# A change to a kernel

A Trainium2 kernel in raw Bass. Each change is traced through the code before it is run; then its result is given, and at the end why.

## The inputs

From the reference program:

~~~python
kernel_name = 'mk_adaln_d2_jaxref_r8_f7e1dc'
~~~

The reference program's inputs, by name, type and shape:

~~~text
L0_attn_hidden_states: float32 [2, 1024, 256]
L0_attn_in_proj_w: float32 [1024, 256]
L0_attn_conv_w: float32 [512, 4]
L0_attn_conv_b: float32 [512]
L0_attn_x_proj_w: float32 [48, 512]
L0_attn_dt_proj_w: float32 [512, 16]
L0_attn_dt_proj_b: float32 [512]
L0_attn_A_log: float32 [512, 16]
L0_attn_D: float32 [512]
L0_attn_out_proj_w: float32 [256, 512]
L0_ffn_router_w: float32 [8, 256]
L0_ffn_gate_w: float32 [8, 688, 256]
L0_ffn_up_w: float32 [8, 688, 256]
L0_ffn_down_w: float32 [8, 256, 688]
L0_c: float32 [2, 256]
L0_wmod: float32 [256, 1536]
L1_attn_Wq: float32 [3, 256, 256]
L1_attn_Wk: float32 [3, 256, 256]
L1_attn_Wv: float32 [3, 256, 256]
L1_attn_fc_w: float32 [256, 256]
L1_attn_fc_b: float32 [256]
L1_ffn_norm1_w: float32 [256]
L1_ffn_norm2_w: float32 [256]
L1_ffn_wq: float32 [256, 2048]
L1_ffn_wk: float32 [256, 512]
L1_ffn_wv: float32 [256, 512]
L1_ffn_wo: float32 [2048, 256]
L1_ffn_gate_w: float32 [256, 8]
L1_ffn_w1: float32 [8, 256, 512]
L1_ffn_w3: float32 [8, 256, 512]
L1_ffn_w2: float32 [8, 512, 256]
L1_c: float32 [2, 256]
L1_wmod: float32 [256, 1536]
~~~

## The kernel

This version passes the check below. Parts that the changes do not touch are left out, as marked.

~~~python
from contextlib import ExitStack, contextmanager
import numpy as np
import concourse.bass as bass
from concourse import mybir
P = 128
F32 = mybir.dt.float32
BF16 = mybir.dt.bfloat16
F32R = mybir.dt.float32r
I32 = mybir.dt.int32
U32 = mybir.dt.uint32
ALU = mybir.AluOpType
ACT = mybir.ActivationFunctionType
AX_X = mybir.AxisListType.X
B, L, D = 2, 1024, 256
NT = B * L // P
TB = L // P
KC = D // P
EPS = 1e-5
DI, NS, DTR, DC = 512, 16, 16, 4
CD = DI // P
# ... lines 21 to 25 left out
SA, CA, GA, SB, CB, GB = range(6)
class Own:
    def __init__(self, eng, sem):
        self.eng, self.sem, self.base, self.n = eng, sem, 0, 0
    def mark(self, ins):
        ins.then_inc(self.sem, 1)
        self.n += 1
    def wait(self):
        self.eng.wait_ge(self.sem, self.base + self.n)
# ... lines 35 to 49 left out
def flat(ap):
    return ap.rearrange("p a b -> p (a b)")
def dve_rstd(dve, own, src, nrm, g, turn, rms, landed=None):
    st, mean, var, sd, rstd, t = nrm
# ... lines 54 to 75 left out
    st, mean, var, sd, rstd, t = nrm
# ... lines 77 to 81 left out
def over(ap, n):
    p, d = ap.shape
    return ap.rearrange("p (a d) -> p a d", a=1).to_broadcast([p, n, d])
def modvec(mod, b, which):
    return mod[:, ds(b), ds(which * D, D)].rearrange("p a d -> p (a d)")
def modulation(nc, g, c_in, wmod, c_next, wmod_next, hidden, ident_in):
    ctx = ExitStack()
    with ctx:
        sb = lambda n, s, d=F32: ctx.enter_context(nc.sbuf_tensor(f"m_{n}", s, d))
        def sem(n):
            s = ctx.enter_context(nc.semaphore(f"m_{n}"))
            g.spent.append(s)
            return s
# ... lines 95 to 98 left out
        s_mm, s_raw, s_own, s_row, s_rowed, s_fit, s_kept = (sem(n) for n in ("mm", "raw", "own", "row", "rowed", "fit", "kept"))
        mod, ps = g.mod, g.ps
# ... lines 101 to 168 left out
def mamba(nc, g, w_in, conv_w, conv_b, xproj, dtw, dtb, a_log, dskip, w_out):
    ctx = ExitStack()
    with ctx:
        sb = lambda n, s, d=F32: ctx.enter_context(nc.sbuf_tensor(f"mb_{n}", s, d))
        x, mod, ps, ident, nrm = g.x, g.mod, g.ps, g.ident, g.nrm
        def sem(n):
            s = ctx.enter_context(nc.semaphore(f"mb_{n}"))
            g.spent.append(s)
            return s
        st, mean, var, sd, rstd, t_unused = nrm
        BK = B * CD
        NIT = BK * NS
        bb, dg = sb("bb", [P, NS, L]), sb("dg", [P, NS, L])
        ud = sb("ud", [P, 2, 2, L])
# ... lines 183 to 212 stand in the diff
        s_cout = sem("cout")
        s_zero, s_zfill, s_dgout, s_relu = sem("zero"), sem("zfill"), sem("dgout"), sem("relu")
        s_ud, s_xz, s_gout = [sem("ud0"), sem("ud1")], sem("xz"), sem("gout")
        s_bb, s_dgin = [sem(f"bb{q}") for q in range(NS // 2)], [sem(f"dgin{q}") for q in range(NS // 2)]
        s_da, s_dbx, s_h, s_tp, s_ht, s_y = sem("da"), sem("dbx"), sem("h"), sem("tp"), sem("ht"), sem("y")
        s_skip, s_gated, s_gin, s_op, s_res = sem("skip"), sem("gated"), sem("gin"), sem("op"), sem("res")
# ... lines 219 to 226 stand in the diff
            loads = [(cw[:, :, :], conv_w.rearrange("(k p) n -> p k n", p=P)), (cb[:, :], conv_b), (db[:, :], dtb),
                     (dsk[:, :], dskip), (am[:, :, :], a_log.rearrange("(k p) n -> p k n", p=P)),
                     (wx, xproj.rearrange("(k p) n -> p k n", p=P)), (wdt, dtw)]
            for dst, src in loads:
# ... lines 231 to 280 stand in the diff
                if kk > 0:
                    sp.wait_ge(s_gated, kk)
                    sp.dma_start(d_g[kk - 1], xz[:, 0, :]).then_inc(s_gout, 16)
                    sp.wait_ge(s_gout, 16 * kk)
                sp.dma_start(xz[:, 0, :], d_xa[kk]).then_inc(s_xz, 16)
                sp.dma_start(xz[:, 1, :], d_z[kk]).then_inc(s_xz, 16)
            def load_rows(b, q):
                if b > 0:
                    sp.wait_ge(s_dbx, (b * CD - 1) * NS + 2 * q + 2)
                with nc.allow_non_contiguous_dma(reason="one row for all partitions"):
# ... lines 291 to 324 stand in the diff
                        load_diag(1, q - 1)
                    load_ud(kk + 1)
                    load_diag(1, NS // 2 - 1)
                elif kk + 1 < BK:
# ... lines 329 to 335 left out
                    sp.dma_start(gt[b][k], d_g[b * CD + k]).then_inc(s_gin, 16)
            sp.wait_ge(s_gin, 16 * BK)
# ... lines 338 to 400 stand in the diff
                for half in range(2):
                    cut = slice(half * 512, (half + 1) * 512)
                    dve.scalar_tensor_tensor(xz[:, 0, cut], xz[:, 0, cut], dsk[:, kk % CD:kk % CD + 1], ps[:, 6 + half, :],
                                             ALU.mult, ALU.add).then_inc(s_skip, 1)
            for at in range(NIT):
# ... lines 406 to 411 stand in the diff
                if n == 1 and kk > 0:
                    skip(kk - 1)
            skip(BK - 1)
            dve.wait_ge(s_skip, 2 * BK)
            dve.tensor_tensor(xz[:, 0, :], xz[:, 0, :], xz[:, 1, :], ALU.mult).then_inc(s_gated, 1)
            dve.wait_ge(s_tp, 2 * NIT)
            for j in range(NT):
                dve.wait_ge(s_op, j + 1)
                if j >= 2:
                    dve.wait_ge(s_res, j - 1)
                own(dve.tensor_tensor(tmp[:, j % 2, :], ps[:, j % 8, 0:D], mod[:, j // TB, GA * D:(GA + 1) * D], ALU.mult))
                dve.tensor_tensor(x[:, j, :], x[:, j, :], tmp[:, j % 2, :], ALU.add).then_inc(s_res, 1)
        @block.scalar
        def _(act):
            act.wait_ge(s_in, 16 * 7)
# ... lines 427 to 512 stand in the diff
            decay(0)
            decay(1)
            for at in range(NIT):
                for half in range(2):
                    act.wait_ge(s_tp, 2 * at + half + 1)
                    if at >= 2:
                        act.wait_ge(s_y, at - 1)
                    act.activation(hts[:, at % 2, half * 512:(half + 1) * 512], ps[:, 4 + half, :], ACT.Copy).then_inc(s_ht, 1)
                if at + 2 < NIT:
                    decay(at + 2)
# ... lines 523 to 538 stand in the diff
                    pool.wait_ge(s_h, at - 1)
                pool.tensor_tensor(dbx[:, at % 2, :], ud[:, kk % 2, 0, :], bb[:, n, :], ALU.mult).then_inc(s_dbx, 1)
                if n == 3 and kk > 0:
                    pool.wait_ge(s_skip, 2 * kk)
# ... lines 543 to 615 stand in the diff
                    if at >= 1:
                        pe.wait_ge(s_ht, 2 * (at - 1) + half + 1)
                    for q in range(4):
                        c = (4 * half + q) * P
                        tr = pe.transpose(ps[:, 4 + half, q * P:(q + 1) * P], h[:, at % 2, c:c + P], ident[:, :])
# ... lines 621 to 630 stand in the diff
                        pe.wait_ge(s_skip, 2 * kk - 1 + half)
                    for q in range(4):
                        c = (4 * half + q) * P
                        mm = pe.matmul(ps[:, 6 + half, q * P:(q + 1) * P], hts[:, at % 2, c:c + P], dg[:, n, c:c + P],
                                       start=(n == 0 and q == 0), stop=(n == NS - 1), skip_group_check=True)
                mm.then_inc(s_y, 1)
# ... lines 637 to 651 left out
class Carve:
    def __init__(self, ap):
        self.ap, self.at = ap, 0
    def __call__(self, shape, dtype=F32):
# ... lines 656 to 658 left out
        words = n // 2 if dtype == BF16 else n
# ... lines 660 to 667 left out
def spread(ap, n):
    p, d = ap.shape
    return ap.rearrange("p (d a) -> p d a", a=1).to_broadcast([p, d, n])
# ... lines 671 to 675 left out
def moe(nc, g, layer, F, router, gate_w, up_w, down_w, hs=None, norm_w=None, out=None, ahead=()):
    ctx = ExitStack()
    with ctx:
        sb = lambda n, s, d=F32: ctx.enter_context(nc.sbuf_tensor(f"e{layer}_{n}", s, d))
        sem = lambda n: g.moe_sems[n]
        x, mod, ps, ident = g.x, g.mod, g.ps, g.ident
# ... lines 682 to 684 left out
        NF = len(FCH)
        FULL = F // P
        HALF = NF // 2
        S = SLOT_TILES
        W = D + EXP
        RING = 4
        NG = NT // 4
# ... lines 692 to 694 left out
        xn = g.raw[:, 0:NT * W].rearrange("p (a b) -> p a b", a=NT)
# ... lines 696 to 706 left out
        xT, hT = c([2, KC * P]), c([2, NF * P])
# ... lines 708 to 715 left out
        cmpt, idv, id1, pad = c([S, EXP - 1]), c([2, S]), c([S]), c([S])
# ... lines 717 to 732 left out
        modT = sb("modT", [P, 4 * KC]) if hs is None else None
        nwb = sb("nwb", [P, D]) if norm_w is not None else None
        res = scr.rearrange("p (a b) -> p a b", a=NT)
        rows = nc.dram_tensor(f"e{layer}_rows", [ROWS + P, W], F32, kind="Internal").ap()
        acc = nc.dram_tensor(f"e{layer}_acc", [ROWS + P, D], F32, kind="Internal").ap()
        s_in, s_acc, s_rows, s_pad = sem("in"), sem("acc"), sem("rows"), sem("pad")
        s_w = [sem(f"w{e}") for e in range(EXP)]
        s_own, s_nrm, s_xn, s_wt = sem("own"), sem("nrm"), sem("xn"), sem("wt")
        s_cols, s_modT, s_res = sem("cols"), sem("modT"), sem("res")
        s_tr, s_xT, s_lg, s_lgT, s_bt = sem("tr"), sem("xT"), sem("lg"), sem("lgT"), sem("bt")
# ... lines 743 to 746 left out
        s_thp, s_hts, s_y, s_ys, s_end = sem("thp"), sem("hts"), sem("y"), sem("ys"), sem("end")
# ... lines 748 to 751 left out
        def _(sp):
# ... lines 753 to 772 left out
            with nc.allow_non_contiguous_dma(reason="8 weights of a token"):
                sp.dma_start(rows[0:ROWS, D:W].rearrange("(j p) d -> p j d", p=P), xn[:, :, D:W]).then_inc(s_rows, 16)
            sp.dma_start(rows[ROWS:ROWS + P, :], xn[:, 0, :]).then_inc(s_rows, 16)
            for e in range(2, EXP):
                if e == 3:
# ... lines 778 to 784 stand in the diff
                sp.dma_start(dst, src).then_inc(landed, 16)
            sp.wait_ge(s_add, 16 * S)
            if out is not None:
                sp.dma_start(out, acc[0:ROWS, :]).then_inc(s_end, 16)
# ... lines 789 to 801 stand in the diff
                pool.indirect_dma_start(xin[:, i % RING, :], None, rows[:, :],
# ... lines 803 to 817 left out
        def _(act):
# ... lines 819 to 822 left out
            for r in range(NG):
# ... lines 824 to 828 left out
                for k in range(KC):
                    if hs is None:
                        q = (r // (NG // B)) * 2 * KC + k
                        ins = act.activation(xTg[:, r % 2, k, :], ps[:, 2 * (r % 2) + k, :], ACT.Identity,
# ... lines 833 to 966 left out
        def _(dve):
            own = Own(dve, s_own)
            st, mean, var, sd, rstd, t = nrm
            if hs is None:
                dve_rstd(dve, own, x, nrm, g, 1, False)
                for j in range(NT):
                    ins = dve.tensor_scalar(xn[:, j, 0:D], x[:, j, :], mean[:, j:j + 1], rstd[:, j:j + 1], ALU.subtract, ALU.mult)
# ... lines 974 to 979 left out
            else:
# ... lines 981 to 983 left out
                for j in range(NT):
                    if j == TB:
                        norm.inverse(1, 1)
                    ins = dve.scalar_tensor_tensor(xn[:, j, 0:D], hs[:, j, :], rstd[:, j:j + 1], nwb[:, :], ALU.mult, ALU.mult)
# ... lines 988 to 994 left out
            if hs is None:
                for b in range(B):
                    h = xn[:, b * TB:(b + 1) * TB, 0:D]
                    dve.wait_ge(s_tr, (b + 1) * NG // B)
# ... lines 999 to 1004 stand in the diff
            own(dve.tensor_copy(lg, ps[:, 6, 0:P].rearrange("p (j e) -> p e j", e=EXP)))
# ... lines 1006 to 1038 left out
            own.wait()
            own(dve.tensor_scalar(tilef[:, :], slotf[:, :], 1.0 / P, 0.5 / P - 0.5, ALU.mult, ALU.add))
            own(dve.tensor_scalar(tilef[:, :], tilef[:, :], 12582912.0, -12582912.0, ALU.add, ALU.add))
            own.mark(dve.scalar_tensor_tensor(inf[:, :], tilef[:, :], -float(P), slotf[:, :], ALU.mult, ALU.add))
# ... lines 1043 to 1049 stand in the diff
            for k in range(2):
                own.mark(dve.tensor_tensor(v[:, 1, k * NT:(k + 1) * NT, :], oht[:, k * NT:(k + 1) * NT, :], spread(jcol, S), ALU.mult))
            own.wait()
# ... lines 1053 to 1110 left out
        self.dve, self.own, self.g, self.hs = dve, own, g, hs
# ... lines 1112 to 1114 left out
    def spread(self, b, rms):
        dve, own = self.dve, self.own
        st, mean, var, sd, rstd, t = self.g.nrm
        c = slice(b * TB, (b + 1) * TB)
        own.wait()
        own(dve.tensor_tensor(mean[:, c], st[:, c, 1], st[:, c, 4], ALU.add))
        own(dve.tensor_tensor(t[:, c], st[:, c, 1], st[:, c, 4], ALU.subtract))
        own(dve.scalar_tensor_tensor(t[:, c], t[:, c], 0.25, t[:, c], ALU.mult, ALU.mult))
        own(dve.tensor_tensor(var[:, c], st[:, c, 2], st[:, c, 5], ALU.add))
        own(dve.scalar_tensor_tensor(var[:, c], var[:, c], 1.0 / D, t[:, c], ALU.mult, ALU.add))
        own(dve.tensor_scalar(mean[:, c], mean[:, c], 0.5, None, ALU.mult))
        if rms:
            own(dve.tensor_tensor(t[:, c], mean[:, c], mean[:, c], ALU.mult))
            own(dve.tensor_tensor(var[:, c], var[:, c], t[:, c], ALU.add))
        dve.tensor_scalar(var[:, c], var[:, c], EPS, None, ALU.add).then_inc(self.g.s_var, 1)
    def inverse(self, b, turn):
        dve, own = self.dve, self.own
        st, mean, var, sd, rstd, t = self.g.nrm
# ... lines 1133 to 1140 left out
        mean, rstd = self.g.nrm[1], self.g.nrm[4]
# ... lines 1142 to 1146 left out
        ins = self.dve.tensor_tensor(h, h, over(self.g.mod[:, j0 // TB, which * D:(which + 1) * D], n), op)
        self.own(ins)
    def scaled(self, dst, j0, n, nwb):
        rstd = self.g.nrm[4]
# ... lines 1151 to 1161 left out
class Ahead:
    AHEAD = 4
    def __init__(self, ctx, nc, g, hs):
        sb = lambda n, s, d=F32: ctx.enter_context(nc.sbuf_tensor(f"h_{n}", s, d))
        sem = lambda n: ctx.enter_context(nc.semaphore(f"h_{n}"))
        self.hs = hs
        self.hT, self.wh = ([sb(n + half, shape, F32R) for half in ("hi", "lo")] for n, shape in (("hT", [P, KC, L]), ("wh", [P, KC, WC])))
# ... lines 1169 to 1173 left out
        at, part = 0, {}
# ... lines 1175 to 1201 left out
        sb = lambda n, s, d=F32: ctx.enter_context(nc.sbuf_tensor(f"a1_{n}", s, d))
        sem = lambda n: ctx.enter_context(nc.semaphore(f"a1_{n}"))
        x, mod, ps, ident, hs = g.x, g.mod, g.ps, g.ident, pre.hs
# ... lines 1205 to 1210 left out
        late_hT = [sb("hT" + half, [P, KC, L], F32R) for half in ("hi", "lo")]
# ... lines 1212 to 1222 left out
        s_fc, s_own, s_xn, s_fold, s_gafb = sem("fc"), sem("own"), sem("xn"), sem("fold"), sem("gafb")
# ... lines 1224 to 1276 left out
        def pair(n):
            return flat(ps[:, 2 * (n % 2):2 * (n % 2) + 2, :])
# ... lines 1279 to 1386 left out
            def product(n):
                act.wait_ge(s_prod, n + 1)
                if n >= 4:
                    act.wait_ge(s_wl, n - 3)
                act.activation(flat(wf[:, n % 4, :, :]), ps[:, product_bank(n), :], ACT.Copy, scale=1.0 if n % 2 == 0 else 1.0 / AH).then_inc(s_wf, 1)
                act.wait_ge(s_wf, n + 1)
                act.activation(wm[HI][:, n, :, :], wf[:, n % 4, :, :], ACT.Copy).then_inc(s_wh, 1)
# ... lines 1394 to 1584 left out
        sb = lambda n, s, d=F32: ctx.enter_context(nc.sbuf_tensor(f"a2_{n}", s, d))
        sem = lambda n: ctx.enter_context(nc.semaphore(f"a2_{n}"))
        x, mod, ps, ident = g.x, g.mod, g.ps, g.ident
        SCALE = 1.0 / float(np.sqrt(HD))
        nrm, hs, nwb, w_s, cos, sin, mask, ident_b = g.nrm, pre.hs, pre.nwb, pre.w_s, pre.cos, pre.sin, pre.mask, pre.ident_b
# ... lines 1590 to 1592 left out
        hT, wh = pre.hT, pre.wh
# ... lines 1594 to 1599 left out
        product = pre.cos.rearrange("p (a d) -> p a d", a=4)
# ... lines 1601 to 1677 left out
        bank = {t: (4, 5)[r % 2] for t, r in ring_at.items()}
        home, earlier, holds, at = {}, {}, {}, 0
# ... lines 1680 to 1687 left out
        def pair(n, w=L, p=slice(0, P)):
            first = home[unit_at[n]]
            return flat(ps[p, first:first + -(-w // 512), :])[:, 0:w]
# ... lines 1691 to 1730 left out
                dve.sem_inc(s["res"], 1)
# ... lines 1732 to 1828 left out
                    dve.tensor_tensor(hs[:, c, :], ps[:, bank[what, u, i, h], 0:D], hs[:, c, :], ALU.add).then_inc(s["hs"], 1)
# ... lines 1830 to 2029 left out
        g.mod = ctx.enter_context(nc.sbuf_tensor("mod", [P, B, 6 * D], F32))
        g.ident = ctx.enter_context(nc.sbuf_tensor("ident", [P, P], F32))
        g.ps = ctx.enter_context(nc.psum_tensor("ps", [P, 8, 512], F32))
# ... lines 2033 to 2047 left out
            hs = hsctx.enter_context(nc.sbuf_tensor("hs", [P, NT, D], F32))
# ... lines 2049 to 2061 left out
    xp = a["L0_attn_x_proj_w"]
# ... lines 2063 to 2103 left out
~~~

## The check

Each version is built for the chip and then run in the instruction-level simulator with its race detector on. The run must end, and the outputs must be finite and agree with the reference within bounds. A version can fail by a data race, a semaphore race, a deadlock, NaN or inf, wrong values, a read of memory that it has not written, or a refusal by the build. The simulator fills memory that was never written with NaN and refuses most reads of bytes that still belong to an earlier tile. The race detector takes semaphore waits and drains, with what follows from them, as order. Queue order serves between TensorE's matmuls and transposes, except in the row-tile case below; on another engine it does not order a compute instruction's write after an earlier compute instruction's read, whatever the distance. It also counts as data races, when nothing orders them, two engines on one PSUM bank and 32-partition quadrant, reads included; two matmuls from different row tiles of one tiling mode into one bank and quadrant; and two Pool instructions in which different Q7 cores both read or both write the same 16 partitions, the cores being counted from each operand's start partition. A wait on an engine's compute instruction covers its earlier compute instructions. Most reads of SBUF or PSUM bytes last written under another tensor's name are refused, padding included.

## Change 1, to the kernel above

~~~diff
--- before.py
+++ after.py
@@ -183,30 +183,32 @@
         xz, h, dbx, hts = sb("xz", [P, 2, L]), sb("h", [P, 2, L]), sb("dbx", [P, 2, L]), sb("hts", [P, 2, L])
         cw, cb, db, dsk = sb("cw", [P, CD, DC]), sb("cb", [P, CD]), sb("db", [P, CD]), sb("dsk", [P, CD])
         am = sb("am", [P, CD, NS])
-        ct = sb("ct", [P, TB * NS])
-        xn = bb[:, 0:2, :].rearrange("p a (t d) -> p (a t) d", d=D)
-        hT = [bb[:, 2:4, :], bb[:, 4:6, :]]
-        win = bb[:, 6:8, :]
-        xa = [bb[:, 8:12, :], bb[:, 12:16, :]]
-        dtv, abs_v = [bb[:, 0:4, :], bb[:, 4:8, :]], [dg[:, 12:16, :], bb[:, 8:12, :]]
-        zeros = dg[:, NS - 1, :]
-        words = ud[:, :, :, :].rearrange("p a b l -> p (a b l)")
-        XPW = L + DC - 1
-        xp = words[:, 0:2 * XPW].rearrange("p (a l) -> p a l", a=2)
-        wx = words[:, 2 * L + 64:2 * L + 64 + CD * 80].rearrange("p (k n) -> p k n", k=CD)
-        wdt = words[0:DTR, 3 * L:3 * L + DI]
-        xc, zr = h[:, :, :], xz[:, :, :]
+        two = lambda area: area.rearrange("p a (t d) -> p (a t) d", d=D)
+        xn = [two(dg[:, 0:2, :]), two(dg[:, 4:6, :])]
+        hT = [dg[:, 2:4, :], bb[:, 12:14, :]]
+        win = bb[:, 14:16, :]
+        xa = [[bb[:, 8 + k, :] for k in range(CD)], [dg[:, 12 + k, :] for k in range(CD)]]
+        dtv = [[ud[:, 0, 1, :]] + [bb[:, 4 + k, :] for k in range(1, CD)], [dg[:, 8 + k, :] for k in range(CD)]]
+        uv = [[ud[:, 0, 0, :]] + xa[0][1:], xa[1]]
+        abs_v = [[bb[:, k, :] for k in range(CD)], [dg[:, 4 + k, :] for k in range(CD)]]
+        zeros = dbx[:, 0, :]
+        zr = [xz[:, 0, :], xz[:, 1, :], dbx[:, 0, :], dbx[:, 1, :], h[:, 0, :], h[:, 1, :], xz[:, 0, :], xz[:, 1, :]]
+        words = ud[:, 1, :, :].rearrange("p b l -> p (b l)")
+        wx = words[:, 0:CD * 80].rearrange("p (k n) -> p k n", k=CD)
+        wdt = words[0:DTR, 512:512 + DI]
+        modT = sb("modT", [P, 4 * KC])
+        xc = h[:, :, :]
         xd = [hts[0:80, 0, :], hts[0:80, 1, :]]
         gt = [[bb[:, k, :] for k in range(CD)], [bb[:, 4 + k, :] for k in range(CD - 1)] + [xz[:, 0, :]]]
         wout = bb[:, 7, :].rearrange("p (k n) -> p k n", k=CD)
         tmp = h[:, 0, 0:2 * D].rearrange("p (a d) -> p a d", a=2)
         dram = lambda n, s: nc.dram_tensor(f"mb_{n}", s, F32, kind="Internal").ap()
         d_u, d_dt, d_xa, d_z, d_g = (dram(n, [BK, P, L]) for n in ("du", "ddt", "dxa", "dz", "dgat"))
-        d_b, d_c, d_dg = dram("db_rows", [B, NS, L]), dram("dc_rows", [NS, L]), dram("ddiag", [NS, P, L])
-        s_in, s_win, s_own, s_am, s_pad = sem("in"), sem("win"), sem("own"), sem("am"), sem("pad")
-        s_xn, s_tr, s_ip, s_ev = sem("xn"), sem("tr"), sem("ip"), sem("ev")
+        d_b, d_c, d_dg = dram("db_rows", [B, NS, L]), dram("dc_rows", [B, NS, L]), dram("ddiag", [NS, P, L])
+        s_in, s_win, s_own, s_am = sem("in"), sem("win"), sem("own"), sem("am")
+        s_cols, s_modT, s_xn, s_tr, s_hT, s_ip = sem("cols"), sem("modT"), sem("xn"), sem("tr"), sem("hT"), sem("ip")
         s_tap, s_conv, s_xa, s_z = sem("tap"), sem("conv"), sem("xa"), sem("z")
-        s_dbl, s_xd, s_ctp, s_ct, s_dg = sem("dbl"), sem("xd"), sem("ctp"), sem("ct"), sem("dg")
+        s_dbl, s_xd = sem("dbl"), sem("xd")
         s_dt, s_abs, s_exp, s_log, s_sp, s_u = sem("dt"), sem("abs"), sem("exp"), sem("log"), sem("sp"), sem("u")
         s_zout, s_uout = [sem("zout0"), sem("zout1")], [sem("uout0"), sem("uout1")]
         s_xaout, s_dtout, s_bout = [sem("xaout0"), sem("xaout1")], [sem("dtout0"), sem("dtout1")], sem("bout")
@@ -219,8 +221,9 @@
         block = ctx.enter_context(nc.Block())
         def pair(i):
             return flat(ps[:, 2 * i:2 * i + 2, :])
-        def dt_pair(b, k):
-            return (3, 2, 0, 1)[k] if b == 1 else 3
+        PAIR = {"x": (2, 3, 0, 2, 3, 0, 2, 3), "dt": (1, 0, 1, 0, 3, 1, 0, 2), "z": (3, 1, 0, 2, 3, 1, 0, 2), "narrow": (1, 2)}
+        def ud_landed(kk):
+            return 32 * (kk // 2 + kk % 2)
         @block.sync
         def _(sp):
             sp.dma_start(win, w_in.rearrange("(k p) n -> p k n", p=P)).then_inc(s_win, 16)
@@ -231,50 +234,40 @@
                 sp.dma_start(dst, src).then_inc(s_in, 16)
             sp.wait_ge(s_zero, 1)
             sp.dma_start(d_dg.rearrange("n p l -> p n l"), over(zeros, NS)).then_inc(s_zfill, 16)
-            def spill_z(b, k):
-                sp.wait_ge(s_z, 2 * (b * CD + k) + 2)
-                sp.dma_start(d_z[b * CD + k], zr[:, k % 2, :]).then_inc(s_zout[k % 2], 16)
+            def spill_z(i):
+                sp.wait_ge(s_z, i + 1)
+                sp.dma_start(d_z[i], zr[i]).then_inc(s_zout[i // CD], 16)
             def spill_xa(b, k):
                 sp.wait_ge(s_xa, b * CD + k + 1)
-                sp.dma_start(d_xa[b * CD + k], xa[b][:, k, :]).then_inc(s_xaout[b], 16)
+                sp.dma_start(d_xa[b * CD + k], xa[b][k]).then_inc(s_xaout[b], 16)
             def spill_rows(b):
                 sp.wait_ge(s_xd, b + 1)
+                sp.dma_start(d_c[b], xd[b][32:48, :]).then_inc(s_cout, 16)
                 sp.dma_start(d_b[b], xd[b][64:80, :]).then_inc(s_bout, 16)
-                if b == 1:
-                    sp.dma_start(d_c, xd[b][32:48, :]).then_inc(s_cout, 16)
             def spill_steps(b, k):
                 sp.wait_ge(s_sp, b * CD + k + 1)
-                sp.dma_start(d_dt[b * CD + k], dtv[b][:, k, :]).then_inc(s_dtout[b], 16)
+                sp.dma_start(d_dt[b * CD + k], dtv[b][k]).then_inc(s_dtout[b], 16)
                 sp.wait_ge(s_u, b * CD + k + 1)
-                sp.dma_start(d_u[b * CD + k], xa[b][:, k, :]).then_inc(s_uout[b], 16)
-            for k in range(CD):
-                spill_xa(0, k)
-            for k in range(CD):
-                spill_z(0, k)
-            spill_rows(0)
-            for k in range(CD):
-                spill_xa(1, k)
-            spill_z(1, 0)
-            spill_steps(0, 0)
-            spill_z(1, 1)
-            spill_rows(1)
-            spill_steps(0, 1)
-            spill_z(1, 2)
-            spill_steps(0, 2)
-            spill_z(1, 3)
-            spill_steps(0, 3)
-            def place_words():
+                sp.dma_start(d_u[b * CD + k], uv[b][k]).then_inc(s_uout[b], 16)
+            def place_words(b):
                 flat_dg = d_dg.rearrange("n p l -> n (p l)")
                 sp.wait_ge(s_zfill, 16)
-                sp.wait_ge(s_cout, 16)
+                sp.wait_ge(s_cout, 16 * (b + 1))
                 with nc.allow_non_contiguous_dma(reason="only the diagonals"):
                     for q in range(TB):
                         sp.dma_start(flat_dg[:, q * P:q * P + (P - 1) * (L + 1) + 1:L + 1],
-                                     d_c[:, q * P:(q + 1) * P]).then_inc(s_dgout, 16)
+                                     d_c[b, :, q * P:(q + 1) * P]).then_inc(s_dgout, 16)
             def load_ud(kk):
-                if kk >= 2:
+                if kk == 1:
+                    sp.wait_ge(s_relu, BK)
+                    sp.wait_ge(s_uout[0], 16 * (CD - 1))
+                    sp.wait_ge(s_dtout[0], 16 * (CD - 1))
+                else:
                     sp.wait_ge(s_dbx, (kk - 1) * NS)
                     sp.wait_ge(s_da, (kk - 1) * NS)
+                if kk == CD:
+                    sp.wait_ge(s_uout[1], 16 * CD)
+                    sp.wait_ge(s_dtout[1], 16 * CD)
                 sp.dma_start(ud[:, kk % 2, 0, :], d_u[kk]).then_inc(s_ud[kk % 2], 16)
                 sp.dma_start(ud[:, kk % 2, 1, :], d_dt[kk]).then_inc(s_ud[kk % 2], 16)
             def load_xz(kk):
@@ -291,34 +284,72 @@
                     sp.dma_start(bb[:, 2 * q:2 * q + 2, :], d_b[b, 2 * q:2 * q + 2, :].rearrange(
                         "(a n) l -> a n l", a=1).to_broadcast([P, 2, L])).then_inc(s_bb[q], 16)
             def load_diag(b, q):
-                sp.wait_ge(s_y, (b * CD - 1) * NS + 2 * q + 2)
+                if b > 0:
+                    sp.wait_ge(s_y, (b * CD - 1) * NS + 2 * q + 2)
                 sp.dma_start(dg[:, 2 * q:2 * q + 2, :], d_dg[2 * q:2 * q + 2].rearrange("n p l -> p n l")).then_inc(s_dgin[q], 16)
-            sp.wait_ge(s_dtout[0], 16 * CD)
-            sp.wait_ge(s_uout[0], 16 * CD)
-            load_ud(0)
+            for k in range(CD):
+                spill_xa(0, k)
+            spill_xa(1, 0)
+            spill_rows(0)
+            spill_xa(1, 1)
+            place_words(0)
+            spill_xa(1, 2)
+            spill_xa(1, 3)
+            sp.wait_ge(s_tr, 4)
+            sp.wait_ge(s_dgout, 16 * TB)
+            load_diag(0, 0)
+            spill_rows(1)
+            for k in range(1, CD):
+                spill_steps(0, k)
+            sp.wait_ge(s_u, CD)
             sp.wait_ge(s_bout, 16 * B)
             load_rows(0, 0)
             load_rows(0, 1)
-            for k in range(CD):
-                spill_steps(1, k)
+            sp.wait_ge(s_ip, BK + CD)
+            load_diag(0, 1)
+            sp.wait_ge(s_dtout[0], 16 * (CD - 1))
+            load_rows(0, 2)
+            load_rows(0, 3)
+            sp.wait_ge(s_xaout[0], 16 * CD)
+            sp.wait_ge(s_uout[0], 16 * (CD - 1))
+            load_rows(0, 4)
+            load_rows(0, 5)
+            spill_z(0)
+            spill_z(1)
+            spill_steps(1, 0)
+            spill_z(2)
+            spill_z(3)
+            spill_steps(1, 1)
+            spill_z(4)
+            spill_steps(1, 2)
+            spill_z(5)
+            spill_steps(1, 3)
+            sp.wait_ge(s_log, BK)
+            sp.wait_ge(s_sp, BK)
+            load_diag(0, 2)
+            load_diag(0, 3)
+            spill_z(6)
+            spill_z(7)
+            sp.wait_ge(s_dtout[1], 16 * CD)
+            load_diag(0, 4)
+            load_diag(0, 5)
+            sp.wait_ge(s_xaout[1], 16 * CD)
+            sp.wait_ge(s_uout[1], 16 * CD)
+            load_diag(0, 6)
+            load_diag(0, 7)
+            sp.wait_ge(s_ip, 2 * BK)
+            load_rows(0, 6)
+            load_rows(0, 7)
+            load_ud(1)
             for b in range(B):
-                sp.wait_ge(s_xaout[b], 16 * CD)
-            for q in (4, 5):
-                load_rows(0, q)
-            sp.wait_ge(s_dtout[1], 16 * CD)
-            for q in (2, 3):
-                load_rows(0, q)
-            sp.wait_ge(s_uout[1], 16 * CD)
-            for q in (6, 7):
-                load_rows(0, q)
-            for q in range(2):
-                sp.wait_ge(s_zout[q], 16 * CD)
-            load_ud(1)
+                sp.wait_ge(s_zout[b], 16 * CD)
             load_xz(0)
-            place_words()
+            for q in range(NS // 2):
+                sp.wait_ge(s_dgin[q], 16)
+            place_words(1)
             for kk in range(1, BK):
                 if kk == CD:
-                    sp.wait_ge(s_dgout, 16 * TB)
+                    sp.wait_ge(s_dgout, 32 * TB)
                     load_rows(1, 0)
                     for q in range(1, NS // 2):
                         load_rows(1, q)
@@ -338,63 +369,53 @@
         @block.vector
         def _(dve):
             own = Own(dve, s_own)
-            dve.memset(xp[:, :, 0:DC - 1], 0.0).then_inc(s_pad, 1)
             def normalised(b):
-                if b > 0:
-                    dve.wait_ge(s_tr, 4 * b)
                 for j in range(TB):
                     c = b * TB + j
-                    own.mark(dve.tensor_scalar(xn[:, j, :], x[:, c, :], mean[:, c:c + 1], rstd[:, c:c + 1],
-                                               ALU.subtract, ALU.mult))
-                own.wait()
-                own(dve.tensor_tensor(xn, xn, over(mod[:, b, CA * D:(CA + 1) * D], TB), ALU.mult))
-                dve.tensor_tensor(xn, xn, over(mod[:, b, SA * D:(SA + 1) * D], TB), ALU.add).then_inc(s_xn, 1)
-            def conv(b, k):
-                dve.wait_ge(s_tap, b * CD + k + 1)
+                    ins = dve.tensor_scalar(xn[b][:, j, :], x[:, c, :], mean[:, c:c + 1], rstd[:, c:c + 1], ALU.subtract, ALU.mult)
+                ins.then_inc(s_xn, 1)
+            def conv(i):
+                k = i % CD
+                dve.wait_ge(s_tap, i + 1)
                 for tap in range(DC - 1):
-                    ins = dve.scalar_tensor_tensor(xc[:, k % 2, :], xp[:, k % 2, tap:tap + L], cw[:, k, tap:tap + 1],
-                                                   xc[:, k % 2, :], ALU.mult, ALU.add)
+                    late = DC - 1 - tap
+                    ins = dve.scalar_tensor_tensor(xc[:, i % 2, late:L], pair(PAIR["x"][i])[:, 0:L - late], cw[:, k, tap:tap + 1],
+                                                   xc[:, i % 2, late:L], ALU.mult, ALU.add)
                     if tap < DC - 2:
                         own(ins)
                     else:
                         ins.then_inc(s_conv, 1)
-            def split_xd(b):
-                dve.wait_ge(s_dbl, b + 1)
-                dve.tensor_copy(xd[b], flat(ps[0:80, 4:6, :])).then_inc(s_xd, 1)
-            def columns():
-                dve.wait_ge(s_ctp, 1)
-                dve.tensor_copy(ct[:, :], ps[:, 4, 0:TB * NS]).then_inc(s_ct, 1)
-            def relu(b, k):
-                dve.wait_ge(s_dt, b * CD + k + 1)
-                if b == 0 and k == 0:
-                    dve.wait_ge(s_ip, 16)
-                dve.tensor_scalar(dtv[b][:, k, :], pair(dt_pair(b, k)), db[:, k:k + 1], 0.0, ALU.add, ALU.max).then_inc(s_relu, 1)
-            def steps(b, k):
-                i = b * CD + k
+            def relu(i):
+                dve.wait_ge(s_dt, i + 1)
+                dve.tensor_scalar(dtv[i // CD][i % CD], pair(PAIR["dt"][i]), db[:, i % CD:i % CD + 1], 0.0,
+                                  ALU.add, ALU.max).then_inc(s_relu, 1)
+            def steps(i):
+                b, k = i // CD, i % CD
                 dve.wait_ge(s_log, i + 1)
                 dve.wait_ge(s_relu, i + 1)
-                own(dve.tensor_tensor(dtv[b][:, k, :], dtv[b][:, k, :], abs_v[b][:, k, :], ALU.add))
+                own(dve.tensor_tensor(dtv[b][k], dtv[b][k], abs_v[b][k], ALU.add))
                 dve.sem_inc(s_sp, 1)
                 dve.wait_ge(s_xaout[b], 16 * CD)
-                dve.tensor_tensor(xa[b][:, k, :], dtv[b][:, k, :], xa[b][:, k, :], ALU.mult).then_inc(s_u, 1)
+                dve.tensor_tensor(uv[b][k], dtv[b][k], xa[b][k], ALU.mult).then_inc(s_u, 1)
             normalised(0)
+            dve.wait_ge(s_cols, 1)
+            dve.tensor_copy(modT[:, :].rearrange("p (a b) -> p a b", b=1),
+                            ps[:, 6:8, :].rearrange("p a (q c) -> p (a q) c", c=P)[:, :, 0:1]).then_inc(s_modT, 1)
             normalised(1)
-            for k in range(CD):
-                conv(0, k)
-            split_xd(0)
-            conv(1, 0)
-            columns()
-            for k in range(CD - 1):
-                relu(0, k)
-                conv(1, k + 1)
-            relu(0, CD - 1)
-            split_xd(1)
-            for k in range(CD):
-                steps(0, k)
-            for k in range(CD):
-                relu(1, k)
-            for k in range(CD):
-                steps(1, k)
+            for i in range(6):
+                conv(i)
+            relu(0)
+            conv(6)
+            relu(1)
+            conv(7)
+            relu(2)
+            relu(3)
+            dve.wait_ge(s_dbl, 2)
+            dve.tensor_copy(xd[1], flat(ps[0:80, 2 * PAIR["narrow"][1]:2 * PAIR["narrow"][1] + 2, :])).then_inc(s_xd, 1)
+            for i in range(CD, BK):
+                relu(i)
+            for i in range(BK):
+                steps(i)
             def skip(kk):
                 dve.wait_ge(s_y, (kk + 1) * NS)
                 dve.wait_ge(s_xz, 32 * (kk + 1))
@@ -406,6 +427,8 @@
                 kk, n = at // NS, at % NS
                 dve.wait_ge(s_da, at + 1)
                 dve.wait_ge(s_dbx, at + 1)
+                if at == 0:
+                    dve.wait_ge(s_zout[1], 16 * CD)
                 if at >= 2:
                     dve.wait_ge(s_tp, 2 * (at - 1))
                 dve.tensor_tensor_scan(h[:, at % 2, :], pair(at % 2), dbx[:, at % 2, :], 0.0, ALU.mult, ALU.add).then_inc(s_h, 1)
@@ -427,86 +450,79 @@
             act.activation(am[:, :, :], am[:, :, :], ACT.Exp).then_inc(s_am, 1)
             act.wait_ge(s_am, 1)
             act.activation(am[:, :, :], am[:, :, :], ACT.Copy, scale=-1.0).then_inc(s_am, 1)
-            act.wait_ge(s_pad, 1)
+            act.wait_ge(s_modT, 1)
             def rows_of(b):
                 for q in range(4):
                     act.wait_ge(s_tr, 4 * b + q + 1)
-                    act.activation(hT[b][:, q // 2, (q % 2) * 512:(q % 2) * 512 + 512], ps[:, (b * 20 + q) % 4, :],
-                                   ACT.Copy).then_inc(s_ev, 1)
-            def activated(b, k):
-                act.wait_ge(s_conv, b * CD + k + 1)
-                act.activation(xa[b][:, k, :], xc[:, k % 2, :], ACT.Silu).then_inc(s_xa, 1)
-            def inner(b, c):
-                i = b * CD + c
-                if i >= 2:
-                    act.wait_ge(s_conv, i - 1)
-                for t in range(2):
-                    ticket = b * 20 + 4 + 2 * c + t
-                    act.wait_ge(s_ip, b * 16 + 2 * c + t + 1)
-                    act.activation(xp[:, c % 2, DC - 1 + t * 512:DC - 1 + (t + 1) * 512], ps[:, ticket % 4, :],
-                                   ACT.Copy).then_inc(s_ev, 1)
+                    col = b * 2 * KC + q // 2
+                    act.activation(hT[b][:, q // 2, (q % 2) * 512:(q % 2) * 512 + 512], ps[:, q if b == 0 else 2 + q % 2, :],
+                                   ACT.Identity, bias=modT[:, col + KC:col + KC + 1], scale=modT[:, col:col + 1]).then_inc(s_hT, 1)
+            def tap(i):
+                k = i % CD
+                act.wait_ge(s_ip, i + 1)
                 if i >= 2:
                     act.wait_ge(s_xa, i - 1)
-                act.wait_ge(s_ev, ticket + 1)
-                act.activation(xc[:, c % 2, :], xp[:, c % 2, DC - 1:], ACT.Identity, bias=cb[:, c:c + 1],
-                               scale=cw[:, c, DC - 1:DC]).then_inc(s_tap, 1)
-            def gates(b, k):
-                i = b * CD + k
-                if i >= 2:
-                    act.wait_ge(s_zout[k % 2], 16 * (i // 2))
-                for t in range(2):
-                    ticket = b * 20 + 12 + 2 * k + t
-                    act.wait_ge(s_ip, b * 16 + 8 + 2 * k + t + 1)
-                    act.activation(zr[:, k % 2, t * 512:(t + 1) * 512], ps[:, ticket % 4, :], ACT.Silu).then_inc(s_ev, 1)
-                act.wait_ge(s_ev, ticket + 1)
-                act.sem_inc(s_z, 2)
-            def absolute(b, k):
-                act.wait_ge(s_relu, b * CD + k + 1)
-                if b == 0 and k == 0:
+                act.activation(xc[:, i % 2, :], pair(PAIR["x"][i]), ACT.Identity, bias=cb[:, k:k + 1],
+                               scale=cw[:, k, DC - 1:DC]).then_inc(s_tap, 1)
+            def activated(i):
+                act.wait_ge(s_conv, i + 1)
+                act.activation(xa[i // CD][i % CD], xc[:, i % 2, :], ACT.Silu).then_inc(s_xa, 1)
+            def absolute(i):
+                act.wait_ge(s_dt, i + 1)
+                act.activation(abs_v[i // CD][i % CD], pair(PAIR["dt"][i]), ACT.Abs, bias=db[:, i % CD:i % CD + 1]).then_inc(s_abs, 1)
+            def softened(b):
+                for i in range(b * CD, (b + 1) * CD):
+                    act.wait_ge(s_abs, i + 1)
+                    act.activation(abs_v[b][i % CD], abs_v[b][i % CD], ACT.Exp, scale=-1.0).then_inc(s_exp, 1)
+                for i in range(b * CD, (b + 1) * CD):
+                    act.wait_ge(s_exp, i + 1)
+                    act.activation(abs_v[b][i % CD], abs_v[b][i % CD], ACT.Ln, bias=1.0).then_inc(s_log, 1)
+            def gate(i):
+                act.wait_ge(s_ip, BK + i + 1)
+                if i == 0:
                     act.wait_ge(s_zfill, 16)
-                if b == 1 and k == 0:
-                    act.wait_ge(s_uout[0], 16 * CD)
-                act.activation(abs_v[b][:, k, :], pair(dt_pair(b, k)), ACT.Abs, bias=db[:, k:k + 1]).then_inc(s_abs, 1)
-            def falling(b):
-                for k in range(CD):
-                    act.wait_ge(s_abs, b * CD + k + 1)
-                    act.activation(abs_v[b][:, k, :], abs_v[b][:, k, :], ACT.Exp, scale=-1.0).then_inc(s_exp, 1)
-            def log1p(b):
-                for k in range(CD):
-                    act.wait_ge(s_exp, b * CD + k + 1)
-                    act.activation(abs_v[b][:, k, :], abs_v[b][:, k, :], ACT.Ln, bias=1.0).then_inc(s_log, 1)
+                    act.wait_ge(s_xa, BK)
+                if i == 6:
+                    act.wait_ge(s_zout[0], 16 * CD)
+                act.activation(zr[i], pair(PAIR["z"][i]), ACT.Silu).then_inc(s_z, 1)
             rows_of(0)
-            for k in range(CD):
-                inner(0, k)
-                if k > 0:
-                    activated(0, k - 1)
-            activated(0, CD - 1)
-            for k in range(CD):
-                gates(0, k)
+            tap(0)
+            tap(1)
+            activated(0)
+            tap(2)
             rows_of(1)
-            inner(1, 0)
-            for k in range(1, CD):
-                inner(1, k)
-                activated(1, k - 1)
-                absolute(0, k - 1)
-            activated(1, CD - 1)
-            gates(1, 0)
-            absolute(0, CD - 1)
-            falling(0)
-            log1p(0)
-            for k in range(1, CD):
-                gates(1, k)
-            for k in range(CD):
-                absolute(1, k)
-            falling(1)
-            log1p(1)
-            act.wait_ge(s_relu, BK)
+            activated(1)
+            tap(3)
+            activated(2)
+            tap(4)
+            activated(3)
+            tap(5)
+            activated(4)
+            act.wait_ge(s_dbl, 1)
+            act.activation(xd[0], flat(ps[0:80, 2 * PAIR["narrow"][0]:2 * PAIR["narrow"][0] + 2, :]), ACT.Copy).then_inc(s_xd, 1)
+            tap(6)
+            activated(5)
+            absolute(0)
+            tap(7)
+            activated(6)
+            absolute(1)
+            activated(7)
+            absolute(2)
+            absolute(3)
+            softened(0)
+            for i in range(CD, BK):
+                absolute(i)
+            softened(1)
+            for i in range(BK):
+                gate(i)
             act.wait_ge(s_am, 2)
-            act.wait_ge(s_ev, 40)
+            act.wait_ge(s_z, BK)
             def decay(at):
                 kk, n = at // NS, at % NS
-                if n == 0:
-                    act.wait_ge(s_ud[kk % 2], 32 * (kk // 2 + 1))
+                if at == 0:
+                    act.wait_ge(s_sp, 1)
+                elif n == 0:
+                    act.wait_ge(s_ud[kk % 2], ud_landed(kk))
                 if at >= 2:
                     act.wait_ge(s_h, at - 1)
                 act.activation(pair(at % 2), ud[:, kk % 2, 1, :], ACT.Exp, scale=am[:, kk % CD, n:n + 1]).then_inc(s_da, 1)
@@ -523,16 +539,13 @@
         @block.gpsimd
         def _(pool):
             pool.memset(zeros, 0.0).then_inc(s_zero, 1)
-            pool.wait_ge(s_ct, 1)
-            for n in range(NS):
-                if n == 12:
-                    pool.wait_ge(s_sp, CD)
-                pool.tensor_tensor(dg[:, n, :].rearrange("p (q c) -> p q c", q=TB), over(ident[:, :], TB),
-                                   spread(ct[:, n::NS], P), ALU.mult).then_inc(s_dg, 1)
             for at in range(NIT):
                 kk, n = at // NS, at % NS
-                if n == 0:
-                    pool.wait_ge(s_ud[kk % 2], 32 * (kk // 2 + 1))
+                if at == 0:
+                    pool.wait_ge(s_u, 1)
+                    pool.wait_ge(s_zout[0], 16 * CD)
+                elif n == 0:
+                    pool.wait_ge(s_ud[kk % 2], ud_landed(kk))
                 if kk % CD == 0 and n % 2 == 0:
                     pool.wait_ge(s_bb[n // 2], 16 * (kk // CD + 1))
                 if at >= 2:
@@ -543,73 +556,104 @@
                     pool.tensor_tensor(xz[:, 0, :], xz[:, 0, :], xz[:, 1, :], ALU.mult).then_inc(s_gated, 1)
         @block.tensor
         def _(pe):
+            def columns():
+                for b in range(B):
+                    for q, which in enumerate((CA, SA)):
+                        for k in range(KC):
+                            n = (b * 2 + q) * KC + k
+                            tr = pe.transpose(ps[:, 6 + n // 4, (n % 4) * P:(n % 4 + 1) * P],
+                                              mod[:, b, which * D + k * P:which * D + (k + 1) * P], ident[:, :])
+                tr.then_inc(s_cols, 1)
             def turned(b):
                 pe.wait_ge(s_xn, b + 1)
                 for q in range(4):
-                    ticket = b * 20 + q
-                    if ticket >= 4:
-                        pe.wait_ge(s_ev, ticket - 3)
+                    if b > 0:
+                        pe.wait_ge(s_hT, 4 + q - 1 if q >= 2 else 4)
                     for j in range(4):
-                        tr = pe.transpose(ps[:, ticket % 4, j * P:(j + 1) * P],
-                                          xn[:, 4 * (q % 2) + j, (q // 2) * P:(q // 2 + 1) * P], ident[:, :])
+                        tr = pe.transpose(ps[:, q if b == 0 else 2 + q % 2, j * P:(j + 1) * P],
+                                          xn[b][:, 4 * (q % 2) + j, (q // 2) * P:(q // 2 + 1) * P], ident[:, :])
                     tr.then_inc(s_tr, 1)
-            def projected(b, e0, e1):
-                if e0 == 0:
+            def product(b, c, at):
+                for t in range(2):
+                    for k in range(KC):
+                        mm = pe.matmul(ps[:, 2 * at + t, :], win[:, k, c * P:(c + 1) * P], hT[b][:, k, t * 512:(t + 1) * 512],
+                                       start=(k == 0), stop=(k == KC - 1))
+                mm.then_inc(s_ip, 1)
+            def inner(i):
+                if i >= 3:
+                    pe.wait_ge(s_conv, i - 2)
+                if i == 0:
                     pe.wait_ge(s_win, 16)
-                    pe.wait_ge(s_ev, b * 20 + 4)
-                for e in range(e0, e1):
-                    ticket = b * 20 + 4 + e
-                    pe.wait_ge(s_ev, ticket - 3)
-                    c, t = e // 2, e % 2
-                    for k in range(KC):
-                        mm = pe.matmul(ps[:, ticket % 4, :], win[:, k, c * P:(c + 1) * P], hT[b][:, k, t * 512:(t + 1) * 512],
-                                       start=(k == 0), stop=(k == KC - 1))
-                    mm.then_inc(s_ip, 1)
-            def narrow(b):
-                if b > 0:
-                    pe.wait_ge(s_ct, 1)
-                for k in range(CD):
-                    pe.wait_ge(s_xa, b * CD + k + 1)
-                    for t in range(2):
-                        mm = pe.matmul(ps[0:80, 4 + t, :], wx[:, k, :], xa[b][:, k, t * 512:(t + 1) * 512],
-                                       start=(k == 0), stop=(k == CD - 1))
-                mm.then_inc(s_dbl, 1)
-            def columns():
-                pe.wait_ge(s_xd, 1)
-                for q in range(TB):
-                    tr = pe.transpose(ps[:, 4, q * NS:(q + 1) * NS], xd[0][32:48, q * P:(q + 1) * P], ident[32:48, 32:48])
-                tr.then_inc(s_ctp, 1)
-            def steps(b, k):
+                    pe.wait_ge(s_hT, 4)
+                if i == CD:
+                    pe.wait_ge(s_hT, 8)
+                if i == 1:
+                    pe.wait_ge(s_modT, 1)
+                product(i // CD, i % CD, PAIR["x"][i])
+            def gated(i):
+                if i < CD:
+                    pe.wait_ge(s_abs, (CD + 1, CD + 2, CD + 3, CD + 4)[i])
+                    pe.wait_ge(s_relu, (CD + 1, CD + 2, CD + 3, CD + 4)[i])
+                else:
+                    pe.wait_ge(s_z, i - CD + 1)
+                product(i // CD, CD + i % CD, PAIR["z"][i])
+            def narrow(b, k):
+                if b == 0 and k == 0:
+                    pe.wait_ge(s_in, 16 * 7)
+                    pe.wait_ge(s_hT, 8)
                 if b == 1 and k == 0:
-                    pe.wait_ge(s_xd, 2)
-                if b == 1 and k >= 2:
-                    pe.wait_ge(s_ev, 34 + 2 * k)
-                elif b * CD + k >= 1:
-                    pe.wait_ge(s_abs, min(b * CD + k, CD))
+                    pe.wait_ge(s_conv, 7)
+                pe.wait_ge(s_xa, b * CD + k + 1)
                 for t in range(2):
-                    mm = pe.matmul(ps[:, 2 * dt_pair(b, k) + t, :], wdt[:, k * P:(k + 1) * P],
+                    mm = pe.matmul(ps[0:80, 2 * PAIR["narrow"][b] + t, :], wx[:, k, :], xa[b][k][:, t * 512:(t + 1) * 512],
+                                   start=(k == 0), stop=(k == CD - 1))
+                if k == CD - 1:
+                    mm.then_inc(s_dbl, 1)
+            def steps(i):
+                b, k = i // CD, i % CD
+                pe.wait_ge(s_xd, b + 1)
+                if i == 1:
+                    pe.wait_ge(s_conv, 6)
+                elif i == CD:
+                    pe.wait_ge(s_conv, 8)
+                elif i in (2, 3):
+                    pe.wait_ge(s_abs, i - 1)
+                    pe.wait_ge(s_relu, i - 1)
+                elif i in (5, 6):
+                    pe.wait_ge(s_abs, i - 2)
+                    pe.wait_ge(s_relu, i - 2)
+                for t in range(2):
+                    mm = pe.matmul(ps[:, 2 * PAIR["dt"][i] + t, :], wdt[:, k * P:(k + 1) * P],
                                    xd[b][0:DTR, t * 512:(t + 1) * 512], start=True, stop=True)
                 mm.then_inc(s_dt, 1)
+            columns()
             turned(0)
-            projected(0, 0, 16)
+            inner(0)
+            inner(1)
+            inner(2)
             turned(1)
-            projected(1, 0, 2)
-            pe.wait_ge(s_in, 16 * 7)
-            narrow(0)
-            projected(1, 2, 4)
-            columns()
-            steps(0, 0)
-            for k in range(1, CD):
-                projected(1, 2 * k + 2, 2 * k + 4)
-                steps(0, k)
-            projected(1, 10, 12)
-            narrow(1)
-            projected(1, 12, 14)
-            projected(1, 14, 16)
-            for k in range(CD):
-                steps(1, k)
-            pe.wait_ge(s_abs, BK)
-            pe.wait_ge(s_relu, BK)
+            inner(3)
+            inner(4)
+            narrow(0, 0)
+            narrow(0, 1)
+            inner(5)
+            narrow(0, 2)
+            narrow(0, 3)
+            inner(6)
+            steps(0)
+            inner(7)
+            steps(1)
+            narrow(1, 0)
+            narrow(1, 1)
+            steps(2)
+            narrow(1, 2)
+            steps(3)
+            narrow(1, 3)
+            for i in range(CD, BK):
+                steps(i)
+            for i in range(BK):
+                gated(i)
+            pe.wait_ge(s_z, BK)
             def turn_state(at):
                 pe.wait_ge(s_h, at + 1)
                 for half in range(2):
@@ -621,10 +665,8 @@
                     tr.then_inc(s_tp, 1)
             def sum_state(at):
                 kk, n = at // NS, at % NS
-                if kk == 0 and n == 0:
-                    pe.wait_ge(s_dg, NS)
-                if kk == CD and n % 2 == 0:
-                    pe.wait_ge(s_dgin[n // 2], 16)
+                if kk % CD == 0 and n % 2 == 0:
+                    pe.wait_ge(s_dgin[n // 2], 16 * (kk // CD + 1))
                 for half in range(2):
                     pe.wait_ge(s_ht, 2 * at + half + 1)
                     if n == 0 and kk > 0:
@@ -778,7 +820,7 @@
                     sp.wait_ge(s_xin[0], 16)
                 weights(e)
                 if e == 2 and hs is not None:
-                    sp.wait_ge(s_res, NG)
+                    sp.wait_ge(s_res, 1)
                     sp.dma_start(acc[0:ROWS, :].rearrange("(j p) d -> p j d", p=P), x[:, :, :]).then_inc(s_acc, 16)
             sp.wait_ge(s_rows, 16 * 3)
             for dst, src, landed in ahead:
@@ -789,13 +831,6 @@
                 sp.wait_ge(s_end, 16)
         @block.gpsimd
         def _(pool):
-            if hs is not None:
-                for r in range(NG // B, NG):
-                    four = slice(4 * r, 4 * r + 4)
-                    at = 2 * (r - NG // B)
-                    pool.tensor_tensor(res[:, four, :], hs[:, four, :], over(mod[:, r // (NG // B), GB * D:(GB + 1) * D], 4), ALU.mult).then_inc(s_res, 1)
-                    pool.wait_ge(s_res, at + 1)
-                    pool.tensor_tensor(x[:, four, :], x[:, four, :], res[:, four, :], ALU.add).then_inc(s_res, 1)
             pool.wait_ge(s_rows, 16 * 3)
             pool.wait_ge(s_ids, 1)
             def gather(i):
@@ -999,6 +1034,13 @@
                     own(dve.tensor_tensor(h, h, over(mod[:, b, CB * D:(CB + 1) * D], TB), ALU.mult))
                     ins = dve.tensor_tensor(h, h, over(mod[:, b, SB * D:(SB + 1) * D], TB), ALU.add)
                 ins.then_inc(s_xn, 1)
+            if hs is not None:
+                for r in range(NG // B, NG):
+                    four = slice(4 * r, 4 * r + 4)
+                    own(dve.tensor_tensor(res[:, four, :], hs[:, four, :],
+                                          over(mod[:, r // (NG // B), GB * D:(GB + 1) * D], 4), ALU.mult))
+                    ins = dve.tensor_tensor(x[:, four, :], x[:, four, :], res[:, four, :], ALU.add)
+                ins.then_inc(s_res, 1)
             col = lambda ap: ap.rearrange("p (e j) -> p e j", e=EXP)
             byj = lambda ap: ap.rearrange("p e j -> p j e")
             dve.wait_ge(s_bt, NG)
@@ -1043,7 +1085,7 @@
             if hs is None:
                 dve.wait_ge(s_acc, 16)
             else:
-                dve.wait_ge(s_res, NG)
+                dve.wait_ge(s_res, 1)
             dve.tensor_tensor(oht[:, :, :], over(row40, 2 * NT), spread(tilef[:, :], S), ALU.is_equal).then_inc(s_oht, 1)
             own.wait()
             dve.wait_ge(s_oht, 1)
~~~

### Trace

1. Hunks in order.
   - 183-212: `bb`/`dg`/`ud`/`dbx`/`h`/`xz` get new views. `ct`, `s_ev`, `s_pad`, `s_ct` and `s_dg` go; `modT`, `s_cols`, `s_modT` and `s_hT` arrive; `d_c` gains a batch dimension.
   - 219: the `PAIR` table of PSUM bank pairs and `ud_landed`.
   - 231-335: the SP order of spills, `place_words`, `load_rows`, `load_diag` and `load_ud`.
   - 338-411: Vector `normalised`, `conv`, `relu`, `steps`, plus a wait on `s_zout[1]`.
   - 427-512: Scalar `rows_of`, `tap`, `activated`, `absolute`, `softened`, `gate`.
   - 523-543: Pool loses the diagonal build.
   - 543-630: PE order and bank waits; `s_dgin` serves both batches.
   - moe: the `hs`/`x` update moves from Pool to Vector, and `s_res` counts to 1.

2. Does `modT` hold the right columns? `n = (b * 2 + q) * KC + k` runs over 0..7, four per bank in banks 6 and 7. Column 0 of each 128-wide block is copied into [P, 8, 1]. `rows_of` uses `col = b*4 + q//2` for CA and `col + KC` for SA, which equals the old multiply and add. `inner(1)` is pair 3, banks 6 and 7, and waits `s_modT` 1. The copy precedes every read by `act.wait_ge(s_modT, 1)`. This closes.

3. Does `turned` collide with the evacuation? Batch 0 uses banks 0..3. `inner(0)` waits `s_hT` 4, so pair 0 is free for `inner(2)`. Batch 1 uses banks 2 and 3: q=2 waits 5 and q=3 waits 6, each being the evacuation of its own bank. This closes.

4. Are the pairs reused safely by PE?
   - x is (2,3,0,2,3,0,2,3): `inner(3)` waits `s_conv` 1 and `inner(7)` waits 5, the conv of the previous owner. Conv(i) waits `s_tap` i+1, so the tap read is covered too.
   - narrow(0) in pair 1 waits `s_hT` 8; narrow(1) in pair 2 waits `s_conv` 7, the last x there.
   - dt: steps(0) pair 1 after `s_xd` 1; steps(1) pair 0 after conv 6; steps(2) pair 1 and steps(3) pair 0 after abs and relu 1 and 2; steps(4) pair 3 after conv 8; steps(5), (6) after abs and relu 3 and 4; steps(7) pair 2 after `s_xd` 2.
   - z: gated(0..3) wait abs and relu 5..8, the owners of pairs 3, 1, 0, 2. gated(4..7) wait `s_z` 1..4.
   PE's writes are ordered against both readers.

5. Are the two readers ordered against each other? Vector:
   `dve.wait_ge(s_dt, i + 1)` then `dve.tensor_scalar(dtv..., pair(PAIR["dt"][i]), ...)` with `s_relu`.
   Scalar:
   `act.wait_ge(s_dt, i + 1)` then `act.activation(abs_v..., pair(PAIR["dt"][i]), ACT.Abs, ...)` with `s_abs`.
   The removed line was `act.wait_ge(s_relu, b * CD + k + 1)`, which put Abs after relu.
   Trip i=0: pair 1, banks 2 and 3, all partitions. Vector runs conv(5) then relu(0). Scalar runs tap(6), activated(5), then absolute(0). Activated(5) waits `s_conv` 6, so conv(5) is done, but relu(0) comes after conv(5). Relu(0) waits on nothing but `s_dt` 1.
   Could another semaphore carry the order? Nothing before absolute(0) waits `s_relu`, and nothing before relu(0) waits `s_abs`. PE's `s_relu` waits in steps(2) come later. So neither is ordered.

6. Middle trip i=2: relu(2) follows conv(7), and absolute(2) follows activated(7), which waits `s_conv` 8; relu(2) is still free to run beside it on pair 1. Last trip i=7: relu(7) waits `s_dt` 8, and absolute(7) waits `s_dt` 8 after absolute(6), on banks 4 and 5. Again no order.
   The Trainium skill's PSUM page states that ScalarE and VectorE reading the same bank and quadrant at once collide, read against read included, and that semaphores must guard by bank. The check counts this as a data race. Finding: a bank conflict for each `dt` product.

7. Do the SBUF reuses hold?
   - `load_diag(0, 0)` overwrites `xn[0]` after `s_tr` 4. `load_diag(0, 1)` overwrites `hT[0]` after `s_ip` 12, which is eight inner and four gated products.
   - bb0..3 (`abs_v[0]`) wait `s_u` 4; bb4..7 wait `s_dtout[0]` 48; bb8..11 wait `s_xaout[0]` and `s_uout[0]`; bb12..15 wait `s_ip` 16.
   - dg4..7 wait `s_log` 8 and `s_sp` 8; dg8..15 follow their spills, and `spill_steps(1, 3)` has waited `s_u` 8.
   - `ud[:, 1]` holds `wx` and `wdt` until `s_relu` 8, which follows every `s_dt`.
   - dbx, h, xz: `gate(6)` waits `s_zout[0]` 64, Pool at 0 waits the same, Vector at 0 waits `s_zout[1]` 64, and `load_xz(0)` follows both.
   These close.

8. Are the counts sound? `ud_landed` gives 32 for kk=1, 32 for kk=2, 64 for kk=3, 64 for kk=4, matching one fewer load into slot 0. `s_cout` 16 is met before `spill_rows(1)` issues. `s_dgout` is 128 then 256. `place_words(1)` waits every `s_dgin` at 16, so no load still reads `d_dg`.

9. Can the queues lock? Scalar's tap(6) needs inner(6), which needs conv 4; relu(0) needs steps(0), which needs `s_xd` 1. tap(7) needs `s_xa` 6, already done. narrow(1,2) needs xa 7, from activated(6), after conv(6), which needs tap(6). narrow(1,3) needs activated(7), after conv(7), which follows relu(1). SP's `spill_z(0..3)` precede gate(6)'s need and wait only on `s_ip` 12 and earlier work. No cycle appears.

10. Is the moved moe block sound? Vector waits `own` between the product into `res` and the add into `x`. Only the last add increments `s_res`, and both visible waits expect 1. Lines about other uses of `s_res` are left out; no finding rests on them. The conv is legal too: one PSUM input and one SBUF input, output shifted by `late`, which replaces the zero padding exactly.

11. Weighing: layout, counts and queue order close. The unclosed place is the pair of readers in `relu` and `absolute`, with no semaphore between Scalar and Vector on the same banks. It lacks an order on every schedule, and it comes early, in the mamba stage. The forecast is a data race of the PSUM bank kind, at the first `dt` pair.

Verdict before the run: it fails with a data race (chance of passing: 5 in 100).

### Result

The version failed with a data race.

~~~text
PsumBankConflict: PSUM bank conflict (core 0): Activation READ(ps) and the earlier DVE READ(ps) both use PSUM bank 2, partitions 0-31, and nothing orders them: the earlier instruction is DVE instruction #76 and engine Activation is only synchronized with DVE instructions through #75.
Prior Instruction I-500 : DVE TensorScalarPtr wait:S[mb_dt]>=1 out=[dt.float32@mb_ud_set+1024:[[4096, 128], [1, 1024]]] in=[dt.float32@ps_set+1024:[[4096, 128], [1, 1024]], dt.float32@mb_db_set:[[4, 128], [1, 1]], 0] op0=AluOpType.add reverse0=False op1=AluOpType.max reverse1=False apply_transpose=False is_tensor_scalar_addr=False is_scalar_tensor_tensor=False is_tensor_tensor_scan=False negate_second_output=False  update:S[mb_relu]++1
Current Instruction I-1266 : ACT Activation wait:S[mb_dt]>=1 out=[dt.float32@mb_bb_set:[[16384, 128], [1, 1024]]] in=[dt.float32@ps_set+1024:[[4096, 128], [1, 1024]], dt.float32@mb_db_set:[[4, 128], [1, 1]], 1, 0] func=ActivationFunctionType.Abs  update:S[mb_abs]++1
~~~

## Trying a fix

Step 5 of the trace found this. The current instruction is `absolute(0)`, the earlier one `relu(0)`, DVE instruction #76; both read bank 2 of pair 1 behind `mb_dt` 1. Activation is synchronized only through #75, consistent with `conv(5)`. Abs must wait for `s_relu`.

~~~diff
--- before.py
+++ after.py
@@ -470,4 +470,5 @@
             def absolute(i):
                 act.wait_ge(s_dt, i + 1)
+                act.wait_ge(s_relu, i + 1)
                 act.activation(abs_v[i // CD][i % CD], pair(PAIR["dt"][i]), ACT.Abs, bias=db[:, i % CD:i % CD + 1]).then_inc(s_abs, 1)
             def softened(b):
~~~

Each `relu(i)` increments `s_relu` once, so waiting for `i + 1` orders both readers for all eight `dt` products. No cycle appears: `tap(6)` precedes `absolute(0)`, `tap(7)` precedes `absolute(1)`, and `relu(2)` and `relu(3)` need only earlier Scalar work. PE already waits for both readers before reuse. The remaining risk is a fault hidden behind the first, in the new SBUF views or in the moved moe update, whose surroundings are partly left out. Chance of passing: 84 in 100.

The patched version passed the check.

The run confirms the order that `s_relu` supplies: the patched version passed the check, and was not run on a chip. The patch cures the fault for all eight `dt` products. It gives up the overlap of `relu(i)` with `absolute(i)`. The kept `s_dt` wait adds no order, since `relu(i)` already waits for the same count. The printed code shows no other place to mend, and the run tested no other hunk alone.

## Why change 1 failed

Two engines on one PSUM bank and 32-partition quadrant need an order, reads included; the check states this. A common wait on the producer releases both readers and orders neither. Before change 1, `act.wait_ge(s_relu, b * CD + k + 1)` stood in front of Abs and gave that order. The Trainium skill's PSUM page measures a ScalarE read against a VectorE read as raising `PSUM_COLLISION` with mostly wrong data, so a chip is harmed when the reads overlap (not run).

The trace in hindsight. The forecast was right, and step 5 decided it. Step 6 extends the fault to every `dt` product; the code bears that out for all eight, but the run stopped at the first. Step 9 is wrong where it says that `spill_z(0..3)` wait only on `s_ip` 12 and earlier work: each waits `s_z`, and `spill_z(2)` and `spill_z(3)` also stand behind `spill_steps(1, 0)`, which waits `s_sp` and `s_u` at 5. Those counts need `softened(1)`, which Scalar runs before `gate(0)`, so no cycle follows. Step 10 says that other uses of `s_res` are left out and rests nothing on them. The patched version differs from the failing one only in the `absolute` waits, so its pass supports the closings in steps 2 to 4 and 7 to 10 as far as the simulator goes; it settles nothing about a chip.

To carry over. Two accesses by different engines to one PSUM bank and 32-partition quadrant need an order between them, reads included, because on trn2 they collide when they overlap in time. When a change replaces a wait on the other reader by a wait on the producer, check that something still orders the two reads.
